# A change to a kernel

A Trainium2 kernel in Tile. Each change is traced through the code before it is run; then its result is given, and at the end why.

## The inputs

From the reference program:

~~~python
kernel_name = 'mk_xattn_ffn_d1_seqx_r2_36c7b2'
~~~

The reference program's inputs, by name, type and shape:

~~~text
x: float32 [32, 100, 512]
ctx_1024: float32 [32, 722, 512]
L0_xattn_WQ: float32 [512, 512]
L0_xattn_WK: float32 [512, 512]
L0_xattn_WV: float32 [512, 512]
L0_xattn_Wfc: float32 [512, 512]
L0_xattn_bfc: float32 [512]
L0_ffn_gate_w: float32 [16, 512]
L0_ffn_Wg: float32 [16, 1024, 512]
L0_ffn_Wu: float32 [16, 1024, 512]
L0_ffn_Wd: float32 [16, 512, 1024]
L0_ffn_Ws_g: float32 [1024, 512]
L0_ffn_Ws_u: float32 [1024, 512]
L0_ffn_Ws_d: float32 [512, 1024]
~~~

## The kernel

This version passes the check below.

~~~python
from contextlib import ExitStack, nullcontext
import concourse.bass as bass
import concourse.tile as tile
from concourse import mybir
from concourse._compat import with_exitstack
F32 = mybir.dt.float32
FR = mybir.dt.float32r
U32 = mybir.dt.uint32
AF = mybir.ActivationFunctionType
ALU = mybir.AluOpType
AX = mybir.AxisListType
PSUM = bass.MemoryType.PSUM
B, S, D, H, DK = 32, 100, 512, 16, 32
T = B * S
NE, CAP, FF = 16, 12, 1024
NC4 = D // 128
NFC = FF // 128
NSB = 8
SB = T // NSB
TCKW = dict(schedule_with_timeline_sim=True)
FB = dict(x1=6, xn=2, g=2, h=2)
KVB = [2, 2, 3, 3, 3, 3, 3, 3, 3]
KSTART = [sum(KVB[:j]) for j in range(len(KVB))]
KMAX = 384
KS = 1
FC_AT = 9
BUF = dict(cr=4, raw=6, cx=8, x=5, v=2, kk=2, kt=3, vt=2, q=3, p=5, pt=5, y=2, pj=2, sc=1, tr=2)
GROUPS = [3, 2, 3, 3, 3, 3, 3, 3, 2]
GMAX = 384
NSLOT = B * CAP
NST = NSLOT // 128
EPS = 1e-5
NEG = -3.0e38
ISCALE = 1.0 / (DK ** 0.5)
def f32(ap):
    return ap.bitcast(F32)
class Env:
    pass
def mm3(nc, out, terms, first=True, last=True, by_term=False):
    seq = [(t, p) for p in ((0, 0), (0, 1), (1, 0)) for t in terms]
    if by_term:
        seq = [(t, p) for t in terms for p in ((0, 0), (0, 1), (1, 0))]
    n = len(seq)
    for i, (t, (a, b)) in enumerate(seq):
        r = nc.tensor.matmul(out, t[0][a], t[1][b],
                             start=(first and i == 0), stop=(last and i == n - 1))
    return r.ins
def attention(tc, K, F):
    nc = tc.nc
    with ExitStack() as ctx, ExitStack() as kvctx:
        def pool(name, bufs, stack=ctx, **kw):
            return stack.enter_context(tc.tile_pool(name=name, bufs=bufs, **kw))
        wqp = pool("a_wq", 1)
        xn1 = pool("a_xn1", 1)
        ktp = pool("a_kt", BUF["kt"])
        qp = pool("a_q", BUF["q"])
        cst = pool("a_c", 1)
        stp = pool("a_st", 3)
        vp = pool("a_v", BUF["v"])
        pp = pool("a_p", BUF["p"])
        ptp = pool("a_pt", BUF["pt"])
        yp = pool("a_y", BUF["y"])
        wvp = pool("a_wv", 1, kvctx, side="right")
        vtp = pool("a_vt", BUF["vt"], kvctx, side="right")
        raw = pool("a_raw", BUF["raw"], kvctx, side="right")
        wkp = pool("a_wk", 1, kvctx, side="right")
        kkp = pool("a_kk", BUF["kk"], kvctx, side="right")
        crp = pool("a_cr", BUF["cr"], kvctx, side="right")
        cxp = pool("a_cx", BUF["cx"], kvctx, side="right")
        xp = pool("a_x", BUF["x"], kvctx, side="right")
        xnp = [pool("a_xn0", 1, kvctx, side="right"), xn1]
        scctx = ctx.enter_context(ExitStack())
        ps_kv = pool("a_kv", BUF["pj"], space=PSUM)
        ps_sc = pool("a_sc", BUF["sc"], scctx, space=PSUM, side="right")
        ps_ms = pool("a_ms", BUF["tr"], space=PSUM)
        mask = cst.tile([S, S], F32, name="mask")
        WH, WL = [], []
        for w, wpool in enumerate((wkp, wvp, wqp)):
            WH.append(wpool.tile([128, NC4, D], FR, name=f"wh{w}"))
            WL.append(wpool.tile([128, NC4, D], FR, name=f"wl{w}"))
        nsb = K.nsb
        def split(hi, lo, src, eng=None):
            nc.scalar.copy(hi, src)
            (eng or nc.vector).tensor_tensor(lo, src, f32(hi), ALU.subtract)
        def load_w(w, dk):
            r = raw.tile([128, D], F32, name="raw")
            nc.sync.dma_start(r, K.wA[w, :, dk, :])
            return r
        def split_w(w, dk, r):
            split(WH[w][:, dk, :], WL[w][:, dk, :], r)
        def load_wc(w, c):
            r = raw.tile([128, D], F32, name="raw")
            nc.sync.dma_start(r.rearrange("p (d n) -> p d n", d=NC4),
                              K.wA[w, :, :, c * 128:(c + 1) * 128])
            return r
        def split_wc(w, c, r, eng=None):
            cs = slice(c * 128, (c + 1) * 128)
            split(WH[w][:, :, cs], WL[w][:, :, cs], r.rearrange("p (d n) -> p d n", d=NC4), eng)
        cur = {}
        def ctx_load(j, d):
            t0, n = KSTART[j] * 128, KVB[j] * 128
            cr = crp.tile([128, KMAX], F32, name="cr")
            nc.sync.dma_start(cr[:, 0:n], K.ctxT[d, :, t0:t0 + n])
            cur["cr", j, d] = cr
        def ctx_split(j, d, eng=nc.gpsimd):
            n = KVB[j] * 128
            cr = cur.pop(("cr", j, d))
            h = cxp.tile([128, KMAX], FR, name="cxh")
            l = cxp.tile([128, KMAX], FR, name="cxl")
            nc.scalar.copy(h[:, 0:n], cr[:, 0:n])
            eng.tensor_tensor(l[:, 0:n], cr[:, 0:n], f32(h[:, 0:n]), ALU.subtract)
            cur.setdefault(("ch", j), []).append(h)
            cur.setdefault(("cl", j), []).append(l)
        def x_load(sb, b):
            if b == 0:
                cur["xh", sb] = xnp[sb % 2].tile([128, NC4, SB], FR, name="xnh")
                cur["xl", sb] = xnp[sb % 2].tile([128, NC4, SB], FR, name="xnl")
            xt = xp.tile([S, D], F32, name="xt")
            r0 = (sb * 4 + b) * S
            nc.sync.dma_start(xt, K.x[r0:r0 + S, :])
            cur["x", sb, b] = xt
        def x_stats(sb, b):
            st = stp.tile([S, 6], F32, name="bst")
            mv = stp.tile([S, 2], F32, name="mv")
            rs = stp.tile([S, 1], F32, name="rs")
            nc.vector.bn_stats(st, cur["x", sb, b])
            nc.vector.bn_aggr(mv, st)
            nc.gpsimd.tensor_scalar(rs, mv[:, 1:2], EPS, None, ALU.add)
            nc.gpsimd.tensor_tensor(rs, rs, K.nhalf[0:S, 0:1], ALU.pow)
            cur["mv", sb, b] = mv, rs
        def x_norm(sb, b):
            xt = cur["x", sb, b]
            mv, rs = cur["mv", sb, b]
            nc.vector.tensor_scalar(xt, xt, mv[:, 0:1], rs, ALU.subtract, ALU.mult)
        def x_turn(sb, b):
            xt = cur["x", sb, b]
            tp = ps_ms.tile([128, NC4, 128], F32, name="ms")
            for dk in range(NC4):
                nc.tensor.transpose(tp[:, dk, 0:S], xt[:, dk * 128:(dk + 1) * 128],
                                    K.ident[0:S, 0:S])
            cs = slice(b * S, (b + 1) * S)
            split(cur["xh", sb][:, :, cs], cur["xl", sb][:, :, cs], tp[:, :, 0:S])
        def vproj(j, i):
            ps = ps_kv.tile([128, D], F32, name="kv")
            cs = slice(i * 128, (i + 1) * 128)
            ch, cl = cur["ch", j], cur["cl", j]
            mm3(nc, ps, [((ch[d][:, cs], cl[d][:, cs]),
                          (WH[1][:, d, :], WL[1][:, d, :])) for d in range(NC4)],
                by_term=(j == 0))
            return ps
        def vkeep(j, i, ps):
            v = vtp.tile([128, D], F32, name="vt")
            nc.scalar.copy(v, ps)
            t0 = (KSTART[j] + i) * 128
            nc.sync.dma_start(K.vD[t0:t0 + 128, :], v)
        def kproj(j, c):
            n = KVB[j] * 128
            cs = slice(c * 128, (c + 1) * 128)
            ch, cl = cur["ch", j], cur["cl", j]
            pk = ps_kv.tile([128, D], F32, name="kv")
            mm3(nc, pk[:, 0:n], [((WH[0][:, d, cs], WL[0][:, d, cs]),
                                  (ch[d][:, 0:n], cl[d][:, 0:n])) for d in range(NC4)],
                by_term=(j == 0))
            return pk
        def kkeep(j, c, pk):
            t0, n = KSTART[j] * 128, KVB[j] * 128
            kk = kkp.tile([128, KMAX], F32, name="kk")
            nc.scalar.copy(kk[:, 0:n], pk[:, 0:n])
            nc.sync.dma_start(K.kD[:, c, t0:t0 + n], kk[:, 0:n])
        def kload(u):
            sb, c = divmod(u, NC4)
            kt = ktp.tile([128, SB], F32, name="kt")
            nc.sync.dma_start(kt, K.kD[:, c, sb * SB:(sb + 1) * SB])
            cur["k", u] = kt
        def vload(sb):
            v = vp.tile([S, 4, D], F32, name="v")
            nc.sync.dma_start(v, K.vD[sb * SB:(sb + 1) * SB, :].rearrange("(b s) d -> s b d", b=4))
            for b in range(4):
                cur["v", sb, b] = v[:, b, :]
        def qproj(u):
            sb, c = divmod(u, NC4)
            cs = slice(c * 128, (c + 1) * 128)
            nh, nl = cur["xh", sb], cur["xl", sb]
            pq = ps_kv.tile([128, D], F32, name="kv")
            mm3(nc, pq[:, 0:SB], [((WH[2][:, d, cs], WL[2][:, d, cs]),
                                   (nh[:, d, :], nl[:, d, :])) for d in range(NC4)])
            return pq
        def qkeep(u, pq):
            q = qp.tile([128, SB], F32, name="q")
            nc.scalar.copy(q, pq[:, 0:SB])
            cur["q", u] = q
        def scores(u):
            q, kt = cur["q", u], cur["k", u]
            sc = ps_sc.tile([S, 4, D], F32, name="sc")
            for b in range(4):
                cs = slice(b * S, (b + 1) * S)
                for h in range(4):
                    rows = slice(32 * h, 32 * h + 32)
                    nc.tensor.matmul(sc[:, h, cs], q[rows, cs], kt[rows, cs], start=True, stop=True)
            cur["sc", u] = sc
        def sm_max(u, hb):
            sc = cur["sc", u]
            p = pp.tile([S, 2, 4, S], F32, name="p")
            mx = stp.tile([S, 8], F32, name="mx")
            for bb in range(2):
                b = hb * 2 + bb
                cs = slice(b * S, (b + 1) * S)
                for h in range(4):
                    nc.vector.tensor_tensor_reduce(
                        out=p[:, bb, h, :], in0=sc[:, h, cs], in1=mask, scale=ISCALE,
                        scalar=NEG, op0=ALU.add, op1=ALU.max,
                        accum_out=mx[:, bb * 4 + h:bb * 4 + h + 1])
            pv = p.rearrange("p b h k -> p (b h) k")
            cur["p", u, hb] = p, pv, mx
        def sm_sub(u, hb):
            p, pv, mx = cur["p", u, hb]
            nc.gpsimd.tensor_tensor(pv, pv, mx[:, :, None].to_broadcast([S, 8, S]), ALU.subtract)
        def sm_exp(u, hb):
            pv = cur["p", u, hb][1]
            nc.scalar.activation(pv, pv, AF.Exp)
        def sm_sum(u, hb):
            p, pv, mx = cur["p", u, hb]
            sm = stp.tile([S, 8], F32, name="sm")
            nc.vector.tensor_reduce(sm, pv, AX.X, ALU.add)
            nc.vector.reciprocal(sm, sm)
            cur["sm", u, hb] = sm
        def sm_mul(u, hb):
            pv, sm = cur["p", u, hb][1], cur["sm", u, hb]
            nc.gpsimd.tensor_tensor(pv, pv, sm[:, :, None].to_broadcast([S, 8, S]), ALU.mult)
        def p_turn(u, b):
            p = cur["p", u, b // 2][0]
            tp = ps_ms.tile([128, NC4, 128], F32, name="ms")
            for h in range(4):
                nc.tensor.transpose(tp[0:S, h, 0:S], p[:, b % 2, h, :], K.ident[0:S, 0:S])
            cur["tp", u, b] = tp
        def p_keep(u, b):
            pt = ptp.tile([S, 4, S], F32, name="pt")
            nc.scalar.copy(pt, cur["tp", u, b][0:S, :, 0:S])
            cur["pt", u, b] = pt
        def values(u):
            sb, c = divmod(u, NC4)
            ys = ps_ms.tile([128, NC4, 128], F32, name="ms")
            for b in range(4):
                pt, v = cur["pt", u, b], cur["v", sb, b]
                for h in range(4):
                    d0 = c * 128 + 32 * h
                    nc.tensor.matmul(ys[32 * h:32 * h + 32, b, 0:S], v[:, d0:d0 + 32],
                                     pt[:, h, :], start=True, stop=True)
            cur["y", u] = ys
        def y_keep(u):
            sb, c = divmod(u, NC4)
            y = yp.tile([128, SB], F32, name="y")
            nc.scalar.copy(y.rearrange("p (b s) -> p b s", b=4), cur["y", u][:, :, 0:S])
            q = nc.scalar if u == nsb * NC4 - 1 else nc.sync
            q.dma_start(K.yD[c, :, sb * SB:(sb + 1) * SB], y)
        NU = nsb * NC4
        blocks = range(2, len(KVB))
        def prologue():
            nc.gpsimd.dma_start(mask, K.mask)
            wk = [load_wc(0, 0)]
            for d in range(NC4):
                ctx_load(0, d)
            wk += [load_wc(0, c) for c in range(1, NC4)]
            wv = [load_w(1, 0), load_w(1, 1)]
            split_wc(0, 0, wk[0])
            for d in range(NC4):
                ctx_split(0, d, nc.vector)
            wv.append(load_w(1, 2))
            for b in range(2):
                x_load(0, b)
            p0 = kproj(0, 0)
            split_wc(0, 1, wk[1])
            wv.append(load_w(1, 3))
            kkeep(0, 0, p0)
            p0 = kproj(0, 1)
            split_wc(0, 2, wk[2])
            split_wc(0, 3, wk[3])
            for b in range(2, 4):
                x_load(0, b)
            for d in range(NC4):
                ctx_load(1, d)
            wq = [load_wc(2, 0), load_wc(2, 1)]
            kkeep(0, 1, p0)
            p0 = kproj(0, 2)
            split_w(1, 0, wv[0])
            split_w(1, 1, wv[1])
            kkeep(0, 2, p0)
            p0 = kproj(0, 3)
            split_w(1, 2, wv[2])
            x_stats(0, 0)
            split_w(1, 3, wv[3])
            wq += [load_wc(2, 2), load_wc(2, 3)]
            kkeep(0, 3, p0)
            p0 = vproj(0, 0)
            x_norm(0, 0)
            x_stats(0, 1)
            x_stats(0, 2)
            x_norm(0, 1)
            x_stats(0, 3)
            for d in range(NC4):
                ctx_split(1, d, nc.vector)
            x_norm(0, 2)
            x_norm(0, 3)
            vkeep(0, 0, p0)
            p0 = vproj(0, 1)
            split_wc(2, 0, wq[0])
            for d in range(NC4):
                ctx_load(2, d)
            x_load(1, 0)
            vkeep(0, 1, p0)
            for c in range(NC4):
                kkeep(1, c, kproj(1, c))
                if c == 0:
                    for b in range(4):
                        x_turn(0, b)
                if c:
                    split_wc(2, c, wq[c], nc.gpsimd)
                    ctx_split(2, c - 1)
                else:
                    kload(0)
            ctx_load(3, 0)
            vkeep(1, 0, vproj(1, 0))
        with tc.manual_schedule():
            prologue()
            for u in range(NU):
                sb, c = divmod(u, NC4)
                mine, a, back = u < NU, u - 1, u - 2
                a = a if a >= 0 else None
                back = back if back >= 0 else None
                j, ck = divmod(u - KS, NC4)
                j += 2
                kv = mine and j in blocks
                vv = kv and ck < KVB[j]
                jn, d = divmod(u + NC4 - KS, NC4)
                jn += 2
                jl, dl = divmod(u + NC4 + 2 - KS, NC4)
                jl += 2
                xs = mine and sb + 1 < nsb
                end = u - (NU - 3)
                if mine:
                    if u > 0:
                        kload(u)
                    if jl in blocks and (jl, dl) != (3, 0):
                        ctx_load(jl, dl)
                    sn, bn = divmod(u + 5, NC4)
                    if sn < nsb:
                        x_load(sn, bn)
                if FC_AT <= u < FC_AT + NC4:
                    fr = load_w(3, u - FC_AT)
                if u == FC_AT + NC4:
                    F.load_consts()
                if end == 0:
                    F.chunk_load()
                    F.chunk_load()
                if end == 1:
                    pr.add(0)
                    pr.stats(0)
                    pr.rsqrt(0)
                if end == 2:
                    pr.add(2)
                    pr.stats(2)
                    pr.rsqrt(1)
                    pr.store(0)
                if a is not None:
                    scores(a)
                if u - 3 >= 0:
                    y_keep(u - 3)
                if a is not None:
                    sm_max(a, 0)
                    sm_sub(a, 0)
                    sm_max(a, 1)
                    sm_sub(a, 1)
                if end == 0:
                    pr.bias(0)
                if end == 1:
                    pr.bias(1)
                if end == 2:
                    pr.rsqrt(2)
                if mine:
                    qkeep(u, qproj(u))
                if a is not None:
                    sm_exp(a, 0)
                if end == 0:
                    pr.split_y(0)
                if back is not None:
                    p_turn(back, 0)
                    p_turn(back, 1)
                    p_keep(back, 0)
                    p_keep(back, 1)
                if xs:
                    x_stats(sb + 1, c)
                if end == 0:
                    pr.split_y(1)
                if end == 2:
                    pr.norm(1)
                if a is not None:
                    sm_exp(a, 1)
                    sm_sum(a, 0)
                    sm_mul(a, 0)
                if kv:
                    kkeep(j, ck, kproj(j, ck))
                if end == 1:
                    pr.fc(1)
                    pr.norm(0)
                    F.chunk_split(0, 0)
                if end == 2:
                    pr.turn(0)
                    pr.norm(2)
                if mine and c == 1:
                    vload(sb)
                if back is not None:
                    p_turn(back, 2)
                    p_turn(back, 3)
                    p_keep(back, 2)
                    p_keep(back, 3)
                if xs:
                    x_norm(sb + 1, c)
                if a is not None:
                    sm_sum(a, 1)
                    sm_mul(a, 1)
                if end == 0:
                    pr.split_y(2)
                if end == 1:
                    pr.bias(2, nc.vector)
                    pr.add(1)
                    pr.stats(1)
                if mine and jn in blocks:
                    ctx_split(jn, d)
                if FC_AT <= u < FC_AT + NC4:
                    F.fc_split(u - FC_AT, fr)
                if u == 0:
                    vkeep(1, 1, vproj(1, 1))
                if vv:
                    vkeep(j, ck, vproj(j, ck))
                if xs:
                    x_turn(sb + 1, c)
                if end == 0:
                    pr.fc(0)
                if end == 1:
                    pr.fc(2)
                if end == 2:
                    F.chunk_split(0, 1)
                    pr.turn(1)
                if back is not None:
                    values(back)
                if end == -1:
                    kvctx.close()
                    F.open_first()
                    pr = F.prep(0, lambda: ps_kv.tile([128, D], F32, name="kv"),
                                lambda: ps_ms.tile([128, NC4, 128], F32, name="ms"))
                    pr.load_y()
                    for i in range(pr.nt):
                        pr.load_x(i)
            last = NU - 1
            pr.store(1)
            scores(last)
            y_keep(last - 2)
            for hb in range(2):
                sm_max(last, hb)
                sm_sub(last, hb)
            for b in range(4):
                p_turn(last - 1, b)
                p_keep(last - 1, b)
            pr.turn(2)
            values(last - 1)
            for hb in range(2):
                sm_exp(last, hb)
                sm_sum(last, hb)
                sm_mul(last, hb)
                if hb == 0:
                    y_keep(last - 1)
                    pr.logits()
                    F.chunk_split(0, 2)
            pr.store(2)
            F.chunk_split(1)
            scctx.close()
            F.open_gu()
            F.begin(pr.done())
            pr.tokens()
            for b in range(4):
                p_turn(last, b)
                p_keep(last, b)
            F.begun()
            values(last)
            y_keep(last)
class FeedForward:
    def __init__(self, tc, K, top):
        self.tc, self.K, self.nc = tc, K, tc.nc
        self.starts = [sum(GROUPS[:g]) for g in range(len(GROUPS))]
        self.sw, self.raws, self.asked, self.nxt = {}, {}, 0, 0
        self.pend = self.late = None
        self.scat = {}
        def pool(name, bufs):
            return top.enter_context(tc.tile_pool(name=name, bufs=bufs, side="right"))
        wfp = pool("f_wf", 1)
        self.wfh = wfp.tile([128, NC4, D], FR, name="wfh")
        self.wfl = wfp.tile([128, NC4, D], FR, name="wfl")
        self.bfc = wfp.tile([128, D], F32, name="bfc")
        self.base = wfp.tile([128, 4], F32, name="base")
        self.gr = wfp.tile([128, NC4, NE], F32, name="gr")
        self.gw = wfp.tile([128, NC4, 64], FR, name="gw")
        self.LG = wfp.tile([128, T // 128, NE], F32, name="LG")
        self.stacks = [top.enter_context(ExitStack()) for _ in range(3)]
    def load_consts(self):
        nc, K, gw, gr = self.nc, self.K, self.gw, self.gr
        nc.sync.dma_start(self.bfc, K.bfc)
        nc.sync.dma_start(self.base, K.base)
        nc.sync.dma_start(gr, K.gwT)
        nc.gpsimd.memset(f32(gw), 0.0)
        nc.scalar.copy(gw[:, :, 0:NE], gr)
        nc.vector.tensor_tensor(gw[:, :, 32:32 + NE], gr, f32(gw[:, :, 0:NE]), ALU.subtract)
    def fc_split(self, d, r):
        nc = self.nc
        nc.scalar.copy(self.wfh[:, d, :], r)
        nc.vector.tensor_tensor(self.wfl[:, d, :], r, f32(self.wfh[:, d, :]), ALU.subtract)
    def pool(self, k, name, bufs, **kw):
        return self.stacks[k].enter_context(
            self.tc.tile_pool(name=name, bufs=bufs, reuse_waits="tile", **kw))
    def open_first(self):
        def pool(name, bufs):
            return self.pool(0, name, bufs, side="right")
        self.stp = pool("f_st", 4)
        self.bigp = pool("f_big", 2)
        self.yp = pool("f_y", 1)
        self.rawp = pool("f_raw", 2)
        self.x1p = pool("f_x1", FB["x1"])
        self.xnp = pool("f_xn", FB["xn"])
        self.wp = [pool("f_w0", 1), pool("f_w1", 1)]
        self.xtp = [pool("f_xt0", 1)]
        self.gp = pool("f_g", FB["g"])
        self.hp = pool("f_h", FB["h"])
    def open_gu(self):
        self.ps_gu = self.pool(1, "f_gu", 3, space=PSUM, side="right")
    def open_rest(self):
        def pool(name, bufs, **kw):
            return self.pool(2, name, bufs, **kw)
        self.wp += [pool(f"f_w{f}", 1) for f in range(2, NFC)]
        self.xtp.append(pool("f_xt1", 1))
        self.cst = pool("f_c", 1)
        self.ps_m = pool("f_m", 2, space=PSUM)
        self.ps_dn = pool("f_dn", 3, space=PSUM)
    def xt_tiles(self):
        p = self.xtp[self.nxt % 2]
        self.nxt += 1
        return (p.tile([128, NC4, GMAX], FR, name="xh"), p.tile([128, NC4, GMAX], FR, name="xl"))
    def chunk_load(self):
        n = self.asked
        if n < NFC * (self.K.ne + 2):
            self.raws[n] = self.rawp.tile([128, 3 * D], F32, name="wraw")
            e = n // NFC % (self.K.ne + 1)
            self.nc.sync.dma_start(self.raws[n], self.K.wE[e, n % NFC])
            self.asked += 1
    def chunk_split(self, n, part=None):
        nc, f = self.nc, n % NFC
        if n not in self.sw:
            hl = self.wp[f].tile([128, 2, 3 * D], FR, name=f"whl{f}")
            self.sw[n] = hl[:, 0, :], hl[:, 1, :]
        h, l = self.sw[n]
        r = self.raws[n]
        cs = slice(0, 3 * D) if part is None else slice(part * D, (part + 1) * D)
        nc.scalar.copy(h[:, cs], r[:, cs])
        nc.vector.tensor_tensor(l[:, cs], r[:, cs], f32(h[:, cs]), ALU.subtract)
        if part in (None, 2):
            self.chunk_load()
    def prep(self, g, pm=None, pt=None):
        if pm is None:
            pm = lambda: self.ps_m.tile([128, D], F32, name="m")
            pt = lambda: pm().rearrange("p (c t) -> p c t", c=NC4)
        return Prep(self, g, pm, pt)
    def gate_up(self, n, xh, xl, nt):
        return self.hidden(nt, *self.gate_up_mm(n, xh, xl, nt))
    def gate_up_mm(self, n, xh, xl, nt):
        nc, t = self.nc, nt * 128
        wh, wl = self.sw[n]
        pg = self.ps_gu.tile([128, D], F32, name="gu")
        pu = self.ps_gu.tile([128, D], F32, name="gu")
        for o, p in ((0, pg), (D, pu)):
            mm3(nc, p[:, 0:t], [((wh[:, o + d * 128:o + d * 128 + 128],
                                  wl[:, o + d * 128:o + d * 128 + 128]),
                                 (xh[:, d, 0:t], xl[:, d, 0:t])) for d in range(NC4)])
        return pg, pu, wh, wl
    def hidden(self, nt, pg, pu, wh, wl):
        nc, t = self.nc, nt * 128
        g = self.gp.tile([128, GMAX], F32, name="g")
        nc.scalar.activation(g[:, 0:t], pg[:, 0:t], AF.Gelu)
        nc.vector.tensor_tensor(g[:, 0:t], g[:, 0:t], pu[:, 0:t], ALU.mult)
        hh = self.hp.tile([128, GMAX], FR, name="hh")
        hl = self.hp.tile([128, GMAX], FR, name="hl")
        nc.scalar.copy(hh[:, 0:t], g[:, 0:t])
        nc.vector.tensor_tensor(hl[:, 0:t], g[:, 0:t], f32(hh[:, 0:t]), ALU.subtract)
        return hh, hl, wh, wl
    def down(self):
        if not self.pend:
            return
        acc, f, nt, sink, (hh, hl, wh, wl) = self.pend
        self.pend = None
        for i in range(nt):
            cs = slice(i * 128, (i + 1) * 128)
            if f == 0:
                acc.append(self.ps_dn.tile([128, D], F32, name="dn"))
            mm3(self.nc, acc[i], [((hh[:, cs], hl[:, cs]), (wh[:, 2 * D:], wl[:, 2 * D:]))],
                first=(f == 0), last=(f == NFC - 1))
            if f == NFC - 1:
                sink(i, acc[i])
    def begin(self, ready):
        self.ready = {0: ready}
        xh, xl, x1s = ready
        self.started = self.gate_up_mm(0, xh, xl, GROUPS[0])
    def begun(self):
        self.started = self.hidden(GROUPS[0], *self.started)
    def job(self, e, xh, xl, nt, sink, mid, post):
        acc = []
        for f in range(NFC):
            if self.started:
                parts, self.started = self.started, None
            else:
                parts = self.gate_up(e * NFC + f, xh, xl, nt)
            for p in mid.get(f, []):
                p()
            self.down()
            self.pend = acc, f, nt, sink, parts
            for p in post.get(f, []):
                p()
    def run(self):
        self.open_rest()
        ng = len(GROUPS) - 1
        def at(d, f, *calls):
            d.setdefault(f, []).extend(calls)
        for g in range(ng):
            mid, post = {}, {}
            if g == 0:
                for f in range(NFC - 2):
                    at(post, f, lambda f=f: self.chunk_split(f + 2))
            if g + 1 < ng:
                p = self.prep(g + 1)
                z = 0
                if g + 2 == ng:
                    z = 2
                    q = Late(self, ng)
                    at(post, 0, q.split_y)
                    at(mid, 1, lambda: q.fc(0))
                    at(mid, 2, lambda: q.fc(1))
                    for i in range(q.nt):
                        at(post, 1 + i, lambda q=q, i=i: q.ln(i))
                        at(post, 2 + i, lambda q=q, i=i: q.store(i))
                        at(mid, 3 + i, lambda q=q, i=i: q.turn(i))
                    at(mid, 5, q.logits)
                    at(post, 5, q.tokens)
                at(post, z, p.load_y, *[lambda i=i: p.load_x(i) for i in range(p.nt)])
                at(post, z + 1, *[lambda i=i: p.bias(i) for i in range(p.nt)])
                at(post, z + 1, p.split_y)
                for i in range(p.nt):
                    f = z + 2 + i
                    at(mid, f, lambda p=p, i=i: p.fc(i))
                    at(post, f, lambda p=p, i=i: p.ln(i))
                    at(post, min(f + 1, 7), lambda p=p, i=i: p.store(i))
                    at(mid, min(f + 2, 7), lambda p=p, i=i: p.turn(i))
                if z == 0:
                    at(mid, 7, p.logits)
                    at(post, 7, p.tokens)
            if g + 3 == ng:
                q = Late(self, ng)
                at(post, 6, q.load_y)
                at(post, 7, q.bias)
            if g == ng - 1:
                r = self.route = Route(self)
                at(mid, 0, p.logits)
                at(post, 0, p.tokens, lambda: Route.softmax(self))
                at(mid, 1, lambda: r.turn(0, 12))
                at(mid, 2, lambda: r.turn(12, 12), lambda: r.turn(24, 1))
                at(post, 2, r.load)
                at(post, 3, *[lambda j=j: r.top(j) for j in range(4)], r.exchange)
                at(mid, 5, r.slots)
                at(post, 5, lambda: self.gather(0, r))
                for i in range(NST):
                    at(mid, 7, lambda i=i: self.gturn(0, i))
                for f in range(1, NFC):
                    at(post, f, lambda f=f: self.chunk_split(NFC + f - 1))
            xh, xl, x1s = self.ready.pop(g)
            self.job(0, xh, xl, GROUPS[g], self.shared_sink(self.starts[g], x1s), mid, post)
            if g + 1 < ng:
                self.ready[g + 1] = p.done()
        for e in range(self.K.ne):
            mid, post = {}, {}
            if e + 1 < self.K.ne:
                at(post, 0, lambda: self.gather(e + 1, r))
                for i in range(NST):
                    at(mid, 3 + i, lambda i=i: self.gturn(e + 1, i))
            else:
                at(post, 0, self.late.load)
            at(post, 0, lambda: self.chunk_split(NFC * (e + 2) - 1))
            for f in range(1, NFC):
                at(post, f, lambda f=f: self.chunk_split(NFC * (e + 2) + f - 1))
            xh, xl = self.xg
            self.job(e + 1, xh, xl, NST, self.expert_sink(e), mid, post)
        q, ne = self.late, self.K.ne
        xh, xl = self.xg
        self.job(ne + 1, xh, xl, q.nt, q.sink, {},
                 {0: [lambda: self.chunk_split(NFC * (ne + 2) - 1)], 5: [q.load_out]})
        self.down()
    def shared_sink(self, t0, x1s):
        def sink(i, ps):
            self.nc.vector.tensor_tensor(x1s[i], ps, x1s[i], ALU.add)
            self.nc.sync.dma_start(self.K.out[(t0 + i) * 128:(t0 + i + 1) * 128, :], x1s[i])
        return sink
    def gather(self, e, r):
        nc = self.nc
        self.gx = self.bigp.tile([128, NST, D], F32, name="big")
        for j in range(NST):
            i = e * NST + j
            nc.gpsimd.indirect_dma_start(
                out=self.gx[:, j, :], out_offset=None, in_=self.K.xn,
                in_offset=bass.IndirectOffsetOnAxis(ap=r.isl[:, i:i + 1], axis=0))
    def gturn(self, e, j):
        nc = self.nc
        if j == 0:
            self.xg = self.xt_tiles()
        xh, xl = self.xg
        tp = self.ps_m.tile([128, D], F32, name="m")
        for d in range(NC4):
            nc.tensor.transpose(tp[:, d * 128:(d + 1) * 128],
                                self.gx[:, j, d * 128:(d + 1) * 128], self.K.ident)
        tv = tp.rearrange("p (c t) -> p c t", c=NC4)
        cs = slice(j * 128, (j + 1) * 128)
        nc.scalar.copy(xh[:, :, cs], tv)
        nc.vector.tensor_tensor(xl[:, :, cs], tv, f32(xh[:, :, cs]), ALU.subtract)
    def expert_sink(self, e):
        nc, tc, scat, r = self.nc, self.tc, self.scat, self.route
        def sink(j, ps):
            i = e * NST + j
            o = self.x1p.tile([128, D], F32, name="x1")
            nc.scalar.activation(o, ps, AF.Copy, scale=r.wsl[:, i:i + 1])
            ins = nc.gpsimd.indirect_dma_start(
                out=self.K.out, out_offset=bass.IndirectOffsetOnAxis(ap=r.isl[:, i:i + 1], axis=0),
                in_=o, in_offset=None, compute_op=ALU.add).ins
            for x in scat.get(e, []):
                tc.declare_no_dep(ins, x, reason="one expert's slots are different tokens")
            for x in scat.get(e - 1, []):
                tc.add_manual_dep(ins, x.name, mybir.DependencyInfo(
                    mybir.DependencyClass.Sync, mybir.DependencyReason.DATA))
            scat.setdefault(e, []).append(ins)
        return sink
class Prep:
    def __init__(self, F, g, pm, pt):
        self.F, self.pm, self.pt = F, pm, pt
        self.t0, self.nt = F.starts[g], GROUPS[g]
        self.xb, self.ps, self.mv, self.xn = {}, {}, {}, {}
        self.xh = None
    def load_y(self):
        F, n, t0 = self.F, self.nt * 128, self.t0
        self.yr = F.bigp.tile([128, NC4, GMAX], F32, name="big")
        F.nc.sync.dma_start(self.yr[:, :, 0:n],
                            F.K.yD[:, :, t0 * 128:t0 * 128 + n].rearrange("c p t -> p c t"))
    def split_y(self, i=None):
        nc, yr, n = self.F.nc, self.yr, self.nt * 128
        if not i:
            self.yh = self.F.yp.tile([128, NC4, GMAX], FR, name="yh")
            self.yl = self.F.yp.tile([128, NC4, GMAX], FR, name="yl")
        cs = slice(0, n) if i is None else slice(i * 128, (i + 1) * 128)
        nc.scalar.copy(self.yh[:, :, cs], yr[:, :, cs])
        nc.vector.tensor_tensor(self.yl[:, :, cs], yr[:, :, cs], f32(self.yh[:, :, cs]), ALU.subtract)
    def rows(self, i):
        return slice((self.t0 + i) * 128, (self.t0 + i + 1) * 128)
    def load_x(self, i):
        self.xb[i] = self.F.x1p.tile([128, D], F32, name="x1")
        self.F.nc.sync.dma_start(self.xb[i], self.F.K.x[self.rows(i), :])
    def bias(self, i, eng=None):
        (eng or self.F.nc.gpsimd).tensor_tensor(self.xb[i], self.xb[i], self.F.bfc, ALU.add)
    def fc(self, i):
        F, cs = self.F, slice(i * 128, (i + 1) * 128)
        self.ps[i] = self.pm()
        mm3(F.nc, self.ps[i], [((self.yh[:, d, cs], self.yl[:, d, cs]),
                                (F.wfh[:, d, :], F.wfl[:, d, :])) for d in range(NC4)])
    def add(self, i):
        self.F.nc.vector.tensor_tensor(self.xb[i], self.ps.pop(i), self.xb[i], ALU.add)
    def stats(self, i):
        F, nc = self.F, self.F.nc
        st = F.stp.tile([128, 6], F32, name="bst")
        mv = F.stp.tile([128, 2], F32, name="mv")
        nc.vector.bn_stats(st, self.xb[i])
        nc.vector.bn_aggr(mv, st)
        self.mv[i] = mv
    def rsqrt(self, i):
        F, nc = self.F, self.F.nc
        rs = F.stp.tile([128, 1], F32, name="rs")
        nc.gpsimd.tensor_scalar(rs, self.mv[i][:, 1:2], EPS, None, ALU.add)
        nc.gpsimd.tensor_tensor(rs, rs, F.K.nhalf[:, 0:1], ALU.pow)
        self.mv[i] = self.mv[i], rs
    def norm(self, i):
        F, nc = self.F, self.F.nc
        mv, rs = self.mv[i]
        xn = F.xnp.tile([128, D], F32, name="xn")
        nc.vector.tensor_scalar(xn, self.xb[i], mv[:, 0:1], rs, ALU.subtract, ALU.mult)
        self.xn[i] = xn
    def ln(self, i):
        self.add(i)
        self.stats(i)
        self.rsqrt(i)
        self.norm(i)
    def store(self, i):
        self.F.nc.sync.dma_start(self.F.K.xn[self.rows(i), :], self.xn[i])
    def turn(self, i):
        F, nc, cs = self.F, self.F.nc, slice(i * 128, (i + 1) * 128)
        if self.xh is None:
            self.xh, self.xl = F.xt_tiles()
        tv = self.pt()
        for d in range(NC4):
            nc.tensor.transpose(tv[:, d, :], self.xn[i][:, d * 128:(d + 1) * 128], F.K.ident)
        nc.scalar.copy(self.xh[:, :, cs], tv)
        nc.vector.tensor_tensor(self.xl[:, :, cs], tv, f32(self.xh[:, :, cs]), ALU.subtract)
    def logits(self):
        F, nc, n = self.F, self.F.nc, self.nt * 128
        lg = self.pm()
        for t, xx in enumerate((self.xh, self.xl)):
            for d in range(NC4):
                nc.tensor.matmul(lg[0:64, 0:n], F.gw[:, d, :], xx[:, d, 0:n],
                                 start=(t == 0 and d == 0), stop=(t == 1 and d == NC4 - 1))
        lt = F.yp.tile([NE, D], F32, name="so")
        nc.scalar.copy(lt[:, 0:n], lg[32:32 + NE, 0:n])
        nc.vector.tensor_tensor(lt[:, 0:n], lt[:, 0:n], lg[0:NE, 0:n], ALU.add)
        self.lt = lt
    def tokens(self):
        F, nc, nt, t0 = self.F, self.F.nc, self.nt, self.t0
        tk = self.pm()
        for i in range(nt):
            nc.tensor.transpose(tk[:, i * NE:(i + 1) * NE], self.lt[:, i * 128:(i + 1) * 128],
                                F.K.ident[0:NE, 0:NE])
        nc.vector.tensor_copy(F.LG[:, t0:t0 + nt, :],
                              tk[:, 0:nt * NE].rearrange("p (i e) -> p i e", e=NE))
    def done(self):
        return self.xh, self.xl, [self.xb[i] for i in range(self.nt)]
class Late(Prep):
    def __init__(self, F, g):
        if F.late is None:
            F.late = self
            m = lambda: F.ps_m.tile([128, D], F32, name="m")
            super().__init__(F, g, m, lambda: m().rearrange("p (c t) -> p c t", c=NC4))
        else:
            self.__dict__ = F.late.__dict__
    def load_y(self):
        F = self.F
        super().load_y()
        x = F.bigp.tile([128, NC4, GMAX], F32, name="big").rearrange("p c t -> p (c t)")
        for i in range(self.nt):
            self.xb[i] = x[:, i * D:(i + 1) * D]
            F.nc.sync.dma_start(self.xb[i], F.K.x[self.rows(i), :])
    def bias(self):
        for i in range(self.nt):
            super().bias(i)
    def store(self, i):
        super().store(i)
        self.F.nc.sync.dma_start(self.F.K.out[self.rows(i), :], self.xb[i])
    def tokens(self):
        super().tokens()
        n = self.nt * 128
        for k, t in enumerate((self.xh, self.xl)):
            self.F.nc.sync.dma_start(self.F.K.xT[k], f32(t[:, :, 0:n]))
    def load(self):
        F, n = self.F, self.nt * 128
        F.xg = F.xt_tiles()
        for k, t in enumerate(F.xg):
            F.nc.sync.dma_start(f32(t[:, :, 0:n]), F.K.xT[k])
    def load_out(self):
        F = self.F
        self.o = []
        for i in range(self.nt):
            o = F.x1p.tile([128, D], F32, name="x1")
            F.nc.sync.dma_start(o, F.K.out[self.rows(i), :])
            self.o.append(o)
    def sink(self, i, ps):
        F = self.F
        F.nc.vector.tensor_tensor(self.o[i], ps, self.o[i], ALU.add)
        F.nc.sync.dma_start(F.K.out[self.rows(i), :], self.o[i])
class Route:
    def __init__(self, F):
        self.F, self.nc = F, F.nc
    @staticmethod
    def softmax(F):
        nc, LG, NT = F.nc, F.LG, T // 128
        sm = F.cst.tile([128, 2, NT], F32, name="rsm")
        nc.vector.tensor_reduce(sm[:, 0], LG, AX.X, ALU.max)
        nc.vector.tensor_tensor(LG, LG, sm[:, 0, :, None].to_broadcast([128, NT, NE]), ALU.subtract)
        nc.scalar.activation(LG, LG, AF.Exp)
        nc.vector.tensor_reduce(sm[:, 1], LG, AX.X, ALU.add)
        nc.vector.reciprocal(sm[:, 1], sm[:, 1])
        nc.vector.tensor_tensor(LG, LG, sm[:, 1, :, None].to_broadcast([128, NT, NE]), ALU.mult)
    def turn(self, b0, nb):
        F, nc = self.F, self.nc
        so = F.bigp.tile([128, NC4, GMAX], F32, name="big").rearrange("p c t -> p (c t)")
        for t0 in range(0, nb, 4):
            nt = min(4, nb - t0)
            tb = F.ps_m.tile([128, D], F32, name="m")
            for i in range(nt):
                nc.tensor.transpose(tb[0:NE, i * 128:(i + 1) * 128], F.LG[:, b0 + t0 + i, :],
                                    F.K.ident)
            nc.vector.tensor_copy(so[0:NE, t0 * 128:(t0 + nt) * 128], tb[0:NE, 0:nt * 128])
        nc.sync.dma_start(F.K.sD[:, b0 * 128:(b0 + nb) * 128], so[0:NE, 0:nb * 128])
    def load(self):
        F, nc = self.F, self.nc
        sc = F.bigp.tile([128, NC4, GMAX], F32, name="big")
        self.sv, self.s2 = sc[:, :, 0:S], sc[:, :, S:2 * S]
        nc.sync.dma_start(self.sv, F.K.sD.rearrange("e (b t) -> (e b) t", t=S)
                          .rearrange("(p j) t -> p j t", j=4))
        self.v8 = F.cst.tile([128, 4, 16], F32, name="v8")
        self.i8 = F.cst.tile([128, 4, 16], U32, name="i8")
    def top(self, j):
        nc, v8, i8, sv, s2 = self.nc, self.v8, self.i8, self.sv, self.s2
        nc.vector.max(v8[:, j, 0:8], sv[:, j, :])
        nc.vector.max_index(i8[:, j, 0:8], v8[:, j, 0:8], sv[:, j, :])
        nc.vector.match_replace(s2[:, j, :], v8[:, j, 0:8], sv[:, j, :], -1.0)
        nc.vector.max(v8[:, j, 8:16], s2[:, j, :])
        nc.vector.max_index(i8[:, j, 8:16], v8[:, j, 8:16], s2[:, j, :])
    def exchange(self):
        F, nc = self.F, self.nc
        pk = F.cst.tile([128, 2, 4, CAP], F32, name="pk")
        nc.vector.tensor_copy(pk[:, 0], self.v8[:, :, 0:CAP])
        nc.vector.tensor_copy(pk[:, 1], self.i8[:, :, 0:CAP])
        nc.vector.tensor_tensor(pk[:, 1], pk[:, 1],
                                F.base[:, :, None].to_broadcast([128, 4, CAP]), ALU.add)
        nc.sync.dma_start(F.K.rD.rearrange("t (p s) -> p t s", p=128),
                          pk.rearrange("p t j c -> p t (j c)"))
        self.rr = F.cst.tile([NE * NST, 2, 128], F32, name="rr")
        nc.sync.dma_start(self.rr, F.K.rD.rearrange("t (i l) -> i t l", l=128))
    def slots(self):
        F, nc, n = self.F, self.nc, NE * NST
        ps = F.ps_m.tile([128, D], F32, name="m")
        for t in range(2):
            nc.tensor.transpose(ps[:, t * n:(t + 1) * n], self.rr[:, t, :], F.K.ident[0:n, 0:n])
        self.wsl = F.cst.tile([128, n], F32, name="wsl")
        self.isl = F.cst.tile([128, n], U32, name="isl")
        nc.vector.tensor_copy(self.wsl, ps[:, 0:n])
        nc.vector.tensor_copy(self.isl, ps[:, n:2 * n])
@with_exitstack
def tile_kernel(ctx, tc, x, ctxT, wA, wE, bfc, gwT, ident, mask, base, out):
    nc = tc.nc
    K = Env()
    K.nsb, K.ne = NSB, NE
    K.x, K.ctxT, K.wA, K.wE, K.bfc, K.gwT, K.mask, K.base, K.out = \
        x, ctxT, wA, wE, bfc, gwT, mask, base, out
    dram = ctx.enter_context(tc.tile_pool(name="dram", bufs=1, space=bass.MemoryType.DRAM))
    K.kD = dram.tile([128, NC4, T], F32, name="kD")
    K.vD = dram.tile([T, D], F32, name="vD")
    K.yD = dram.tile([NC4, 128, T], F32, name="yD")
    K.xn = dram.tile([T, D], F32, name="xnD")
    K.xT = dram.tile([2, 128, NC4, GROUPS[-1] * 128], F32, name="xTD")
    K.sD = dram.tile([NE, T], F32, name="sD")
    K.rD = dram.tile([2, NE * NSLOT], F32, name="rD")
    top = ctx.enter_context(tc.tile_pool(name="top", bufs=1))
    K.ident = top.tile([128, 128], F32, name="ident")
    K.nhalf = top.tile([128, 4], F32, name="nhalf")
    nc.scalar.dma_start(K.ident, ident)
    nc.vector.memset(K.nhalf, -0.5)
    F = FeedForward(tc, K, ctx)
    attention(tc, K, F)
    E = mybir.EngineType
    with tc.manual_schedule(engines={E.PE, E.Activation, E.DVE, E.SP}):
        F.run()
def kernel(**inputs):
    import numpy as np
    import concourse.bacc as bacc
    from concourse.bass_utils import run_bass_kernel_spmd
    g = {k: np.asarray(v) for k, v in inputs.items()}
    a, m = "L0_xattn_", "L0_ffn_"
    def kxm(w):
        return w.T.reshape(NC4, 128, -1).transpose(1, 0, 2)
    def chunks(wg, wu, wd):
        parts = []
        for w in (wg, wu):
            t = w.reshape(NFC, 128, NC4, 128).transpose(0, 3, 2, 1)
            parts.append(t.reshape(NFC, 128, D))
        parts.append(wd.T.reshape(NFC, 128, D))
        return np.concatenate(parts, axis=2)
    wE = [chunks(g[m + "Ws_g"], g[m + "Ws_u"], g[m + "Ws_d"])]
    for e in range(NE):
        wE.append(chunks(g[m + "Wg"][e], g[m + "Wu"][e], g[m + "Wd"][e]))
    ctx = g["ctx_1024"][:, :S]
    rows = np.arange(128)[:, None] * 4 + np.arange(4)[None, :]
    arrays = {
        "x": g["x"].reshape(T, D),
        "ctxT": ctx.reshape(T, NC4, 128).transpose(1, 2, 0),
        "wA": np.stack([kxm(g[a + n]) for n in ("WK", "WV", "WQ", "Wfc")]),
        "wE": np.stack(wE),
        "bfc": np.broadcast_to(g[a + "bfc"], (128, D)),
        "gwT": kxm(g[m + "gate_w"]),
        "ident": np.eye(128, dtype=np.float32),
        "mask": np.where(np.tril(np.ones((S, S), bool)), 0.0, -1e30).astype(np.float32),
        "base": ((rows % B) * S).astype(np.float32),
    }
    arrays = {k: np.ascontiguousarray(v) for k, v in arrays.items()}
    nc = bacc.Bacc("TRN2", target_bir_lowering=False, num_devices=1)
    args = [nc.dram_tensor(k, list(v.shape), F32, kind="ExternalInput").ap() for k, v in arrays.items()]
    args.append(nc.dram_tensor("out_0_dram", [T, D], F32, kind="ExternalOutput").ap())
    with tile.TileContext(nc, **TCKW) as tc:
        tile_kernel(tc, *args)
    r = run_bass_kernel_spmd(nc, [arrays], core_ids=[0])
    return r.results[0]["out_0_dram"].reshape(B, S, D)
~~~

## The check

Each version is built for the chip and then run in the instruction-level simulator with its race detector on. The run must end, and the outputs must be finite and agree with the reference within bounds. A version can fail by a data race, a semaphore race, a deadlock, NaN or inf, wrong values, a read of memory that it has not written, or a refusal by the build. The simulator fills memory that was never written with NaN and refuses most reads of bytes that still belong to an earlier tile. Tile gives a tile its slot at its first write; tiles of one tag take their slots in the order in which the code first writes them, while other ready work may be reordered; a deadlock over slots is found when the kernel is built. The race detector takes semaphore waits and drains, with what follows from them, as order. Queue order serves between TensorE's matmuls and transposes, except in the row-tile case below; on another engine it does not order a compute instruction's write after an earlier compute instruction's read, whatever the distance. It also counts as data races, when nothing orders them, two engines on one PSUM bank and 32-partition quadrant, reads included; two matmuls from different row tiles of one tiling mode into one bank and quadrant; and two Pool instructions in which different Q7 cores both read or both write the same 16 partitions, the cores being counted from each operand's start partition. A wait on an engine's compute instruction covers its earlier compute instructions. Most reads of SBUF or PSUM bytes last written under another tensor's name are refused, padding included.

## Change 1, to the kernel above

~~~diff
--- before.py
+++ after.py
@@ -635,17 +635,16 @@
                 p = self.prep(g + 1)
                 z = 0
                 if g + 2 == ng:
-                    z = 2
-                    q = Late(self, ng)
-                    at(post, 0, q.split_y)
-                    at(mid, 1, lambda: q.fc(0))
-                    at(mid, 2, lambda: q.fc(1))
+                    z = 1
+                    q = self.late
                     for i in range(q.nt):
-                        at(post, 1 + i, lambda q=q, i=i: q.ln(i))
-                        at(post, 2 + i, lambda q=q, i=i: q.store(i))
-                        at(mid, 3 + i, lambda q=q, i=i: q.turn(i))
-                    at(mid, 5, q.logits)
-                    at(post, 5, q.tokens)
+                        at(mid, i, lambda i=i: q.fc(i))
+                        at(post, i, lambda i=i: q.ln(i))
+                        at(post, 1 + i, lambda i=i: q.store(i))
+                        at(mid, 2 + i, lambda i=i: q.turn(i))
+                    at(post, 3, q.keep)
+                    at(mid, 4, q.logits)
+                    at(post, 4, q.tokens)
                 at(post, z, p.load_y, *[lambda i=i: p.load_x(i) for i in range(p.nt)])
                 at(post, z + 1, *[lambda i=i: p.bias(i) for i in range(p.nt)])
                 at(post, z + 1, p.split_y)
@@ -659,16 +658,18 @@
                     at(mid, 7, p.logits)
                     at(post, 7, p.tokens)
             if g + 3 == ng:
-                q = Late(self, ng)
-                at(post, 6, q.load_y)
-                at(post, 7, q.bias)
+                q = self.late = Late(self, ng)
+                at(post, 5, q.load_y)
+                at(post, 6, q.bias)
+                at(post, 7, q.split_y)
             if g == ng - 1:
                 r = self.route = Route(self)
                 at(mid, 0, p.logits)
                 at(post, 0, p.tokens, lambda: Route.softmax(self))
-                at(mid, 1, lambda: r.turn(0, 12))
-                at(mid, 2, lambda: r.turn(12, 12), lambda: r.turn(24, 1))
-                at(post, 2, r.load)
+                at(mid, 1, lambda: r.turn(0, 8))
+                at(post, 1, lambda: r.turn(8, 4, True), lambda: r.turn(12, 4))
+                at(mid, 2, lambda: r.turn(16, 8, True))
+                at(post, 2, lambda: r.turn(24, 1, True), r.load)
                 at(post, 3, *[lambda j=j: r.top(j) for j in range(4)], r.exchange)
                 at(mid, 5, r.slots)
                 at(post, 5, lambda: self.gather(0, r))
@@ -831,12 +832,8 @@
         return self.xh, self.xl, [self.xb[i] for i in range(self.nt)]
 class Late(Prep):
     def __init__(self, F, g):
-        if F.late is None:
-            F.late = self
-            m = lambda: F.ps_m.tile([128, D], F32, name="m")
-            super().__init__(F, g, m, lambda: m().rearrange("p (c t) -> p c t", c=NC4))
-        else:
-            self.__dict__ = F.late.__dict__
+        m = lambda: F.ps_m.tile([128, D], F32, name="m")
+        super().__init__(F, g, m, lambda: m().rearrange("p (c t) -> p c t", c=NC4))
     def load_y(self):
         F = self.F
         super().load_y()
@@ -850,8 +847,7 @@
     def store(self, i):
         super().store(i)
         self.F.nc.sync.dma_start(self.F.K.out[self.rows(i), :], self.xb[i])
-    def tokens(self):
-        super().tokens()
+    def keep(self):
         n = self.nt * 128
         for k, t in enumerate((self.xh, self.xl)):
             self.F.nc.sync.dma_start(self.F.K.xT[k], f32(t[:, :, 0:n]))
@@ -874,6 +870,7 @@
 class Route:
     def __init__(self, F):
         self.F, self.nc = F, F.nc
+        self.so = None
     @staticmethod
     def softmax(F):
         nc, LG, NT = F.nc, F.LG, T // 128
@@ -884,17 +881,23 @@
         nc.vector.tensor_reduce(sm[:, 1], LG, AX.X, ALU.add)
         nc.vector.reciprocal(sm[:, 1], sm[:, 1])
         nc.vector.tensor_tensor(LG, LG, sm[:, 1, :, None].to_broadcast([128, NT, NE]), ALU.mult)
-    def turn(self, b0, nb):
+    def turn(self, b0, nb, store=False):
         F, nc = self.F, self.nc
-        so = F.bigp.tile([128, NC4, GMAX], F32, name="big").rearrange("p c t -> p (c t)")
-        for t0 in range(0, nb, 4):
-            nt = min(4, nb - t0)
+        if self.so is None:
+            self.so = F.bigp.tile([128, NC4, GMAX], F32, name="big").rearrange("p c t -> p (c t)")
+            self.at = b0
+        for t0 in range(b0, b0 + nb, 4):
+            nt = min(4, b0 + nb - t0)
+            o = (t0 - self.at) * 128
             tb = F.ps_m.tile([128, D], F32, name="m")
             for i in range(nt):
-                nc.tensor.transpose(tb[0:NE, i * 128:(i + 1) * 128], F.LG[:, b0 + t0 + i, :],
-                                    F.K.ident)
-            nc.vector.tensor_copy(so[0:NE, t0 * 128:(t0 + nt) * 128], tb[0:NE, 0:nt * 128])
-        nc.sync.dma_start(F.K.sD[:, b0 * 128:(b0 + nb) * 128], so[0:NE, 0:nb * 128])
+                nc.tensor.transpose(tb[0:NE, i * 128:(i + 1) * 128], F.LG[:, t0 + i, :], F.K.ident)
+            nc.vector.tensor_copy(self.so[0:NE, o:o + nt * 128], tb[0:NE, 0:nt * 128])
+        if store:
+            n = b0 + nb - self.at
+            nc.sync.dma_start(F.K.sD[:, self.at * 128:(self.at + n) * 128],
+                              self.so[0:NE, 0:n * 128])
+            self.so = None
     def load(self):
         F, nc = self.F, self.nc
         sc = F.bigp.tile([128, NC4, GMAX], F32, name="big")
~~~

### Trace

1. The diff, hunk by hunk.
- Job 6 (`g + 2 == ng`, with `ng = 8`): `z` goes from 2 to 1. `q` becomes `self.late`. The late group's fc, ln, store, turn, logits and tokens move one position or more earlier, and `q.keep` is added at post 3. Tags touched include `xh`/`xl`, `m`, `big`, `xn`, `x1`.
- Job 5 (`g + 3 == ng`): `Late` is built and stored here. `load_y` moves to post 5, `bias` to post 6, `split_y` to post 7. Tags: `big`, `yh`, `yl`.
- Job 7: the routing transposes are cut as 8, 4+4, 8 and 1 blocks.
- `Late.__init__`: the sharing of `__dict__` goes. `tokens` is replaced by `keep`, which stores `xT`.
- `Route`: `so` and `at` become state, and `turn` gains `store`.

2. Names. `self.late` is None from `FeedForward.__init__` until g=5 sets it. At g=6 `q = self.late` has `xb`, `yh` and `yl` filled by calls made in job 5. The closures `lambda i=i: q.fc(i)` read `q` while job 6 runs, before `q` is rebound. `q.nt` is 2. No missing attribute appears.

3. Does `q.split_y` at job 5 post 7 overwrite `yh`/`yl` (bufs 1) while p6 still needs them? In job 5, p6 has z=0, so its fc calls are at mid 2, 3 and 4, all before post 7. In job 6 `q.fc(0)` and `q.fc(1)` are at mid 0 and 1, and p7's `split_y` is at post 2, so those reads come first as well.

4. `big`, two slots, in order of first write. p6.yr at job 5 post 0 takes slot 0 and is read last at post 1. q.yr at post 5 takes slot 1, q's x takes slot 0. p7.yr at job 6 post 1 takes slot 1, which q.split_y freed at job 5 post 7. q's x is read last by `q.store(1)` at job 6 post 2. The first `so` at job 7 mid 1 can have slot 0. No cycle here.

5. Routing arithmetic. `turn(0, 8)`: at=0, columns 0 to 1023. `turn(8, 4, True)`: o=1024, up to 1535; n=12, and the store covers sD blocks 0 to 11. The tile holds 4*384 = 1536 columns, so it fits exactly. `turn(12, 4)`: at=12, columns 0 to 511. `turn(16, 8, True)`: o=512 and 1024; n=12. `turn(24, 1, True)`: one block, n=1. In all 25 blocks, each written before its store. `r.load` follows in the same post list and reads all of sD after these stores.

6. `xh`/`xl`: `p = self.xtp[self.nxt % 2]`, each pool with one buffer. Calls in order: p0 takes 0, p1 takes 1, and so on to p6, call 6, pool 0. Job 6 therefore reads pool 0 through `gate_up` for f=0 to 7. The late group, turned at mid 2, is call 7 and takes pool 1, which job 5 has finished with. p7 is call 8 and takes pool 0, the pool job 6 is still reading.

7. When does p7 first write it? `f = z + 2 + i`, turn at `min(f + 2, 7)`. With z=2 that was mid 6 for i=0. With z=1 it is mid 5 for i=0, mid 6 for i=1 and mid 7 for i=2. The first write is `nc.scalar.copy(self.xh[:, :, cs], tv)` on ScalarE. It needs job 6's tile released, so it needs the matmuls of gate_up f=6 and f=7, which the code writes later.

8. Is a wait on later TensorE work fatal in itself? Test the old place, mid 6. After those transposes TensorE runs p7.fc(2), `down` for f=5, whose `hh` is already computed, then gate_up 7. `ps_gu` has 3 buffers. pg7 and pu7 need a third slot only from pg6, whose Gelu was emitted before mid 6. TensorE can therefore reach the end of gate_up 7 without the waiting copy, and the old placement closes.

9. The new place, mid 5. `tc.manual_schedule(engines={E.PE, E.Activation, E.DVE, E.SP})` keeps ScalarE, VectorE and TensorE in code order. ScalarE stands at the p7 xh copy. TensorE goes on:
- gate_up 6 takes pg6 and pu6; the slots of f=5 were freed by hidden(5), which precedes mid 5.
- gate_up 7 takes pg7 in the third slot. pu7 then finds pg6, pu6 and pg7 live. pg6 is released by `nc.scalar.activation(g[:, 0:t], pg[:, 0:t], AF.Gelu)` of f=6, which stands behind the blocked copy on ScalarE.
- The pu7 matmuls read job 6's `xh`, so the copy waits for them.
The cycle is: ScalarE copy of p7 xh → gate_up 7 pu → slot of pg6 → Gelu 6 → behind the copy.

10. A second ring, met even sooner on TensorE. `ps_m` has 2 buffers. Mid 5 takes one for p7.fc(2) (f=5) and one for turn(0). Mid 6 holds turn(1), which needs a third `m`. The fc(2) tile is freed by `add(2)` at post 5 on VectorE, behind the `xl` subtract of turn(0), which reads the `xh` that the copy has not written. The turn(0) tile is itself read by that copy. So turn(1)'s transposes block TensorE before gate_up 7 is reached. Either ring is enough.

11. Could another slot choice avoid it? Each `xtp` pool has bufs 1, and the parity is fixed by the call count. The reuse waits on the old tile's accesses; even byte by byte, gate_up 7 reads columns 0 to 127 of every chunk. GpSimd is left free to reorder but takes no part in either ring.

12. The remaining places. `keep` at post 3 follows q.turn(1) at mid 3, and job 7's gturn takes pool 1 only at mid 7. `q.store` follows `q.ln` by one position. Nothing there is worse.

13. Weighing. Routing, `big` and `yh` hold up. The move of p7.turn(0) from mid 6 to mid 5 makes a slot wait close on itself under fixed engine order, on every schedule. The forecast is a deadlock over slots, found while the kernel is built.

Verdict before the run: it deadlocks (chance of passing: 4 in 100).

### Result

The version deadlocked.

~~~text
DeadlockException: Deadlock detected!
Tile xh_9077 (needed by I-9084, InstTensorCopy from kernel.py::810) is waiting for a slot of tag 'xh' (without tag= or offset=, a tile's tag is its name) of pool 'f_xt0' (bufs=1); all of that tag's slots are held by xh_8468.
Tile m_9152 (needed by I-9153, InstMatmult from kernel.py::809) is waiting for a slot of tag 'm' (without tag= or offset=, a tile's tag is its name) of pool 'f_m' (bufs=2); all of that tag's slots are held by m_9079, m_9086.
If the tiles on a line above must be live at the same time, raise bufs= for their tag or give some of them another tag.
  line 996, in kernel: with tile.TileContext(nc, **TCKW) as tc:
~~~

## Trying a fix

Step 10 found it: xh_9077, copied by I-9084, is p7's turn(0) waiting on job 6's xh_8468; m_9079 is turn(0)'s tile, m_9086 fc(2)'s, m_9152 turn(1)'s. Restoring `z = 2` moves turn(0) to mid 6 and turn(1) behind gate_up 7.

~~~diff
--- before.py
+++ after.py
@@ -636,5 +636,5 @@
                 z = 0
                 if g + 2 == ng:
-                    z = 1
+                    z = 2
                     q = self.late
                     for i in range(q.nt):
~~~

Gelu 6 now precedes the waiting copy, and mid 6 takes only two m tiles, turn(0) and fc(2), so gate_up 7 can end and release xh. The late group keeps its earlier places. Its xn tiles are consumed before p7 needs them, and p7's big tile finds the slot that split_y freed. The routing cuts, never yet run, are the main remaining risk; the SBUF total is unchanged. Chance of passing: 90 in 100.

The patched version passed the check.

The run confirms that `z = 2` cures the deadlock and that the late group's earlier places and the new routing cuts hold together; it proves neither hunk alone, and the patched version was not run on a chip. The patch gives up the one-position advance of p7's work in job 6; `turn(2)` gains nothing from `z = 1`, being at mid 7 either way. Another place, not run, is the turn bound `min(f + 2, 7)`: with `z = 1` kept, only the turns would move later.

## Why change 1 failed

A tile of a one-buffer pool is written only after its last holder's readers, and under `manual_schedule` no TensorE, ScalarE or VectorE work steps ahead of a waiting instruction of its own engine. Here the writer waits for gate_up 7, so nothing that gate_up 7 needs, for itself or through the TensorE work ahead of it, may need that writer. These rules come from the code (`bufs`, the engine list) and the message. Before the change `z = 2` met them: of p7's turns, `turn(0)` alone stood before gate_up 7.

On a chip. The build stops while the instructions are being ordered, so no program exists and nothing reaches a chip.

The trace in hindsight. Steps 6, 7 and 10 decided it; both of step 10's waits are in the message. Step 9 is false in "TensorE goes on", where it lets TensorE reach gate_up 7: `turn(1)` at mid 6 stops it after gate_up 6, as step 10 then says. The `ps_gu` ring is thus never met in this version and the message does not print it. In the patched version it is absent as well, since the Gelu of f=6 again stands ahead of p7's first copy on ScalarE. The recounts of steps 3, 4 and 5 hold: `split_y` before fc at mid 0 and 1, `big` freed in time, 25 blocks in stores of 12, 12 and 1. That the patched version ran settles the doubts about `keep`, `big` and the routing stores for the simulator, with p7's `load_y` at post 2 where step 4 has post 1.

To carry over. When a schedule change moves a tile's first write earlier in a rotation of one-buffer pools, count which pool it gets and whether that pool's last reader, and every PSUM tile taken before that reader, can still be reached in engine order while the write waits.
